# A change to a kernel

A Trainium2 kernel in raw Bass. Each change is traced through the code before it is run; then its result is given, and at the end why.

## The inputs

The reference program's inputs, by name, type and shape:

~~~text
L0_attn_a_x: float32 [4, 256, 256]
L0_attn_a_Wq: float32 [256, 256]
L0_attn_a_bq: float32 [256]
L0_attn_a_Wl: float32 [256, 128]
L0_attn_a_bl: float32 [128]
L0_attn_a_Wk: float32 [128, 256]
L0_attn_a_bk: float32 [256]
L0_attn_a_Wv: float32 [128, 256]
L0_attn_a_bv: float32 [256]
L0_attn_a_Wq2kv: float32 [16, 64]
L0_attn_a_Wkv2h: float32 [64, 16]
L0_attn_a_bkv2h: float32 [16]
L0_attn_a_Wo: float32 [256, 256]
L0_attn_a_bo: float32 [256]
L0_attn_b_wq: float32 [256, 256]
L0_attn_b_wk: float32 [256, 256]
L0_attn_b_wv: float32 [256, 256]
L0_attn_b_wo: float32 [256, 256]
L0_attn_b_inv_freq: float32 [8]
L0_ffn_Wg: float32 [8, 256]
L0_ffn_W1: float32 [896, 256]
L0_ffn_W2: float32 [256, 896]
L0_ffn_W3: float32 [896, 256]
L0_ffn_A1: float32 [8, 32, 256]
L0_ffn_B1: float32 [8, 896, 32]
L0_ffn_A2: float32 [8, 32, 896]
L0_ffn_B2: float32 [8, 256, 32]
L0_ffn_A3: float32 [8, 32, 256]
L0_ffn_B3: float32 [8, 896, 32]
L1_attn_a_Wq: float32 [192, 256]
L1_attn_a_Wk: float32 [192, 256]
L1_attn_a_Wv: float32 [384, 256]
L1_attn_a_Wb: float32 [6, 256]
L1_attn_a_Wa: float32 [6, 256]
L1_attn_a_A_log: float32 [6]
L1_attn_a_dt_bias: float32 [6]
L1_attn_a_conv_wq: float32 [192, 4]
L1_attn_a_conv_wk: float32 [192, 4]
L1_attn_a_conv_wv: float32 [384, 4]
L1_attn_a_Wg: float32 [384, 256]
L1_attn_a_norm_w: float32 [64]
L1_attn_a_Wo: float32 [256, 384]
L1_attn_b_Wqkv_w: float32 [288, 256]
L1_attn_b_Wqkv_b: float32 [288]
L1_attn_b_out_w: float32 [256, 256]
L1_attn_b_out_b: float32 [256]
L1_ffn_proj1: float32 [1024, 256]
L1_ffn_proj1_bias: float32 [1024]
L1_ffn_proj2: float32 [256, 1024]
L1_ffn_proj2_bias: float32 [256]
L1_ffn_gate_w: float32 [256, 8]
~~~

## The kernel

This version passes the check below. Parts that the changes do not touch are left out, as marked.

~~~python
from contextlib import ExitStack
import concourse.bass as bass
from concourse import mybir
F32 = mybir.dt.float32
BF16 = mybir.dt.bfloat16
U32 = mybir.dt.uint32
ALU = mybir.AluOpType
ACT = mybir.ActivationFunctionType
AX = mybir.AxisListType
P = 128
B, T, D = 4, 256, 256
S = 2
NT = T // P
KD = D // P
BANKS, BANK = 8, 512
NEG = -1.0e30
NH, HD = 16, 16
# ... lines 18 to 25 left out
F, E, R, TOPK = 896, 8, 32, 2
FT = F // P
ER = E * R
KER = ER // P
# ... lines 30 to 36 left out
BASE = 16
NBASE = P // BASE
# ... lines 39 to 45 stand in the diff
class Ring:
    def __init__(self):
        self.n = 0
        self.last = [b - BANKS for b in range(BANKS)]
        self.fills = [0] * BANKS
        self.uses = [0] * BANKS
        self.at = {}
# ... lines 53 to 58 left out
    def claim(self, key, fills=1):
        b = self.run.pop(0) if self.run else min(self.lane, key=lambda b: self.last[b])
        self.last[b] = self.n
        self.n += 1
        before = self.uses[b]
        self.uses[b] += 1
        self.at[key] = (b, self.fills[b], before + 1)
        self.fills[b] += fills
        return b, before
    def bank(self, key):
        return self.at[key][0]
    def filled(self, key, fill=1):
# ... lines 71 to 73 left out
def hybrid_kernel(nc, x_in, masks, packs, where, out):
    with ExitStack() as ctx:
# ... lines 76 to 84 left out
        def w3(name, k):
            return w(name).rearrange("p (k n) -> p k n", k=k)
        ident = w("ident")
# ... lines 88 to 93 left out
        sin_t = sb("sin_t", [P, NT, 8])
        cos_t = sb("cos_t", [P, NT, 8])
        trig = sb("trig", [P, 4, NT * 8])
        expA = sb("expA", [P, GH])
        def alternate(make):
            return [make(s) for s in range(S)] * (B // S)
        X = [sb(f"X{s}", [P, NT, D]) for s in range(B)]
        XnT = alternate(lambda s: sb(f"XnT{s}", [P, KD, T]))
        stat = alternate(lambda s: sb(f"stat{s}", [P, NT, 6]))
        mv = alternate(lambda s: sb(f"mv{s}", [P, NT, 2]))
        veps = alternate(lambda s: sb(f"veps{s}", [P, NT]))
        rstd = alternate(lambda s: sb(f"rstd{s}", [P, NT]))
# ... lines 106 to 113 left out
        def part(s, off, shape):
            n = 1
            for d in shape:
                n *= d
            assert off + n <= SCR
            v = scr[s][:, off:off + n]
            if len(shape) == 1:
                return v, off + n
            names = "abcd"[:len(shape)]
            pat = "p (" + " ".join(names) + ") -> p " + " ".join(names)
            return v.rearrange(pat, **{names[i]: shape[i] for i in range(len(shape))}), off + n
        Xn = alternate(lambda s: part(s, 0, [NT, D])[0])
# ... lines 126 to 138 left out
        aT, amT, silu_x, x2T, am2, am2T, am2b = ([] for _ in range(7))
# ... lines 140 to 156 left out
        rot, rtmp, bV, prod, sc, pw = [], [], [], [], [], []
        for s in range(S):
            v, o = part(s, 0, [NT, 2 * NH, HD]); rot.append(v)
            v, o = part(s, o, [NT, HD, NH]); bV.append(v)
            v, o = part(s, o, [NH, NH, HD]); prod.append(v)
            v, _ = part(s, 1536, [2, 2 * NH, HD]); rtmp.append(v)
            v, o = part(s, o, [NT, NH, NH]); sc.append(v)
            v, o = part(s, o, [NT, NH, NH]); pw.append(v)
        bmax = alternate(lambda s: sb(f"bmax{s}", [P, NT, NH]))
        bsum = alternate(lambda s: sb(f"bsum{s}", [P, NT, NH]))
        convT, tokm, gate, kb, bv, KTt, QTt, KbT, QgT, PT = ([] for _ in range(10))
        sqs = []
        kd, kbg, qg, osq, on, onT = ([] for _ in range(6))
# ... lines 170 to 220 left out
        banks = ctx.enter_context(nc.psum_tensor("bank", [P, BANKS * BANK], F32))
        bank = [banks[:, b * BANK:(b + 1) * BANK] for b in range(BANKS)]
# ... lines 223 to 229 left out
        def each(name):
            return [sem(f"{name}{s}") for s in range(S)] * (B // S)
        def nth(s, per, n):
            return s // S * per + n
        full = [sem(f"full{b}") for b in range(BANKS)]
# ... lines 235 to 237 left out
        act_step, dve_step, pool_step = sem("act_step"), sem("dve_step"), sem("pool_step")
        var_ready = each("var_ready")
        rstd_ready = each("rstd_ready")
        xn_ready = each("xn_ready")
# ... lines 242 to 246 left out
        top_exp = each("top_exp")
        onehot_ready = each("onehot_ready")
        am_ready = each("am_ready")
# ... lines 250 to 255 stand in the diff
        tap_ready = each("tap_ready")
        conv_ready = each("conv_ready")
# ... lines 258 to 275 left out
        ring = Ring()
        LAST = [(1, B - 1)]
        def psum(key, *shape):
            v = bank[ring.bank(key)]
            n = 1
            for d in shape:
                n *= d
            v = v[:, 0:n]
            if len(shape) > 1:
                names = "abcd"[:len(shape)]
                v = v.rearrange("p (" + " ".join(names) + ") -> p " + " ".join(names),
                                **{names[i]: shape[i] for i in range(len(shape))})
            return v
        def wait_full(eng, key, fill=1):
            eng.wait_ge(full[ring.bank(key)], ring.filled(key, fill))
        def wait_drained(eng, key):
            eng.wait_ge(drained[ring.bank(key)], ring.drained(key))
        def claim(pe, key, fills=1):
            b, before = ring.claim(key, fills)
            if before:
                pe.wait_ge(drained[b], before)
            return bank[b]
        def drain_of(key):
            return drained[ring.bank(key)]
        def weights_out(eng, k, s, u, b):
# ... lines 301 to 309 left out
            ins.then_inc(drain_of(key), 1)
# ... lines 311 to 335 left out
        def program(stage):
# ... lines 337 to 350 left out
            stream(stage, units(0, 0) + units(0, 1),
                   {5: [("out_in", 0, 0)], 6: [("out_proj", 0, 0), ("norm_x", 1, 0)], 7: [("norm_t", 1, 0)]}, True)
            for other in (("router", 0, 0), ("out_in", 0, 1), ("spread_t", 0, 0), ("top_exp", 0, 0),
# ... lines 354 to 360 stand in the diff
            for other in ffn_in(1, a, 2) + [("norm_t", 6, b)] + ffn_in(1, a, 3) + [("qkv_b", 0, b)] + \
                    half_(1, a, 0) + half_(1, a, 1):
# ... lines 363 to 377 left out
            experts(stage, 0, c, {"f1": [("weights", 0, (d, 1))],
                                  2: [("values", 0, (d, 1)), ("scores", 0, (d, 2))],
                                  "f3": [("values_t", 0, (d, 1))], 3: [("weights", 0, (d, 2))],
                                  "f4": [("values", 0, (d, 2))], 4: [("scores", 0, (d, 3)),  ("values_t", 0, (d, 2))],
                                  5: [("weights", 0, (d, 3))],
# ... lines 383 to 389 stand in the diff
            for other in [("norm_t", 6, d)] + ffn_in(1, c, 2) + [("qkv_b", 0, d)] + ffn_in(1, c, 3):
# ... lines 391 to 395 left out
        def border(stage, a, b):
# ... lines 397 to 402 left out
            for other in [("out_in", 1, a), ("ffn_in", 0, (b, 3)), ("out_proj", 1, a), ("norm_x", 7, a),
                          ("ffn_half", 0, (b, 0)), ("ffn_half", 0, (b, 1)), ("ffn_out", 0, b), ("norm_x", 6, b),
                          ("norm_t", 7, a), ("ffn_in", 1, (a, 0)),
                          ("ffn_in", 1, (a, 1))]:
# ... lines 407 to 424 stand in the diff
            stage("lora", 1, a)
            stage("spread_t", 1, b)
# ... lines 427 to 469 left out
        def token_heads(s):
# ... lines 471 to 481 stand in the diff
            beside["down11"] = [("norm_t", 3, s)]
            return beside
        def experts(stage, k, s, beside):
            def others(slot):
                for b in beside.get(slot, ()):
                    stage(*b)
            for m in range(FT + 2):
                if m < FT and (m or (k == 0 and s % 2 == 0)):
                    stage("x_first", k, (s, m))
                others(f"f{m}")
                if m >= 2:
                    stage("x_second", k, (s, m - 2))
                if weave[0] and m >= 4:
                    summing[0] = True
# ... lines 496 to 507 stand in the diff
            def others(i):
                for b in beside.get(i, ()):
                    stage(*b)
# ... lines 511 to 540 left out
        def nothing(k, s):
# ... lines 542 to 544 left out
        def _(sp):
            for s in range(B):
# ... lines 547 to 552 left out
                sp.dma_start(X[s][:, :, :], x_in[s].rearrange("(a p) d -> p a d", p=P)).then_inc(x_loaded[s], 16)
            for s in range(B - 1):
                sp.wait_ge(x_final[s], 1)
                sp.dma_start(out[s].rearrange("(a p) d -> p a d", p=P), X[s][:, :, :]).then_inc(x_stored, 16)
            for a in range(NT):
                sp.wait_ge(x_final[B - 1], a + 1)
                sp.dma_start(out[B - 1, a * P:(a + 1) * P, :], X[B - 1][:, a, :]).then_inc(x_stored, 16)
            sp.wait_ge(x_stored, 16 * (B - 1 + NT))
        @block.tensor
        def _(pe):
            def mm(o, l, r, start, stop=True):
                return pe.matmul(o, l, r, start=start, stop=stop, skip_group_check=True)
            ones4 = identb[:, :].unsqueeze(1).broadcast_to([P, BANK // P, P])
            def warm(o, n):
                for _ in range(n):
                    mm(o.rearrange("p (c t) -> p c t", c=BANK // P), identb[:, :], ones4, True)
            def transposes(key, src, n, idle=0, ready=None):
                o = claim(pe, key)
                warm(o, idle)
                if ready:
                    pe.wait_ge(*ready)
# ... lines 574 to 576 left out
                last.then_inc(full[ring.bank(key)], 1)
            def group(o, pairs, start=True):
# ... lines 579 to 588 stand in the diff
                    for j in range(i, min(i + per, tiles)):
                        last = group(o[:, (j - i) * T:(j - i + 1) * T],
                                     [(weights(c, j), XnT[s][:, c, :]) for c in range(k)])
                    last.then_inc(full[ring.bank(key + (i // per,))], 1)
            def latent(_, s):
                wait_drained(pe, ("xnT", 0, s))
# ... lines 595 to 600 left out
            def kv(_, s):
# ... lines 602 to 610 left out
            def kv_fold(_, s):
# ... lines 612 to 623 left out
            def qkv_b(_, s):
                wait_drained(pe, ("xnT", 6, s))
# ... lines 626 to 700 left out
            def router(k, s):
# ... lines 702 to 705 left out
                wait_drained(pe, ("xnT", ln, s))
# ... lines 707 to 713 left out
            def spread_t(k, s):
# ... lines 715 to 721 left out
            def spread(k, s):
# ... lines 723 to 730 left out
            def x_first(k, sm):
# ... lines 732 to 735 left out
                c0 = slice(m * P, (m + 1) * P)
# ... lines 737 to 745 left out
            def x_second(k, sm):
# ... lines 747 to 750 left out
                c0 = slice(m * P, (m + 1) * P)
                pe.wait_ge(x2_first[s], nth(s, 2 * FT, k * FT + m + 1))
                if m == 0:
                    pe.wait_ge(am_ready[s], nth(s, 8, 4 * (k + 1)))
# ... lines 755 to 768 stand in the diff
                last.then_inc(full[ring.bank(("down", r, i, a))], 1)
            def down_sum(k, sm):
                s, m = sm
                r = (k, s)
# ... lines 773 to 809 stand in the diff
            def head_out(_, s):
                wait_drained(pe, ("bctxT", s))
# ... lines 812 to 817 left out
            def delta_gate(_, s):
                wait_drained(pe, ("xnT", 4, s))
# ... lines 820 to 831 left out
            def delta_conv(_, si):
                s, i = si
                wqkv = w3("c_wqkv", KD)
                o = claim(pe, ("cv", s, i))
                for j in range(2):
                    c0 = slice((2 * i + j) * P, (2 * i + j + 1) * P)
# ... lines 838 to 848 left out
            def delta_decay(_, s):
# ... lines 850 to 853 left out
                mm(o[:, GH:2 * GH], w("low_strict"), gl[:, 0, :], True).then_inc(full[ring.bank(("gd", s))], 1)
# ... lines 855 to 1011 left out
            def ffn_in(k, si):
# ... lines 1013 to 1016 left out
                wait_drained(pe, ("xnT", 5 + 2 * k, s))
                w1 = w3("f_w1", KD)
                o = claim(pe, ("h", r, i))
                for j in range(2):
                    c0 = slice((2 * i + j) * P, (2 * i + j + 1) * P)
                    last = group(o[:, j * T:(j + 1) * T], [(w1[:, c, c0], XnT[s][:, c, :]) for c in range(KD)])
                last.then_inc(full[ring.bank(("h", r, i))], 1)
            def ffn_half(k, sa):
# ... lines 1025 to 1031 left out
                for m in range(HT1):
                    if a == 0 and m % 2 == 0:
                        wait_drained(pe, ("h", r, m // 2))
# ... lines 1035 to 1041 stand in the diff
                         head_out=head_out, delta_gate=delta_gate, delta_conv=delta_conv, delta_log=nothing, delta_g1=nothing, conv_silu=nothing,
                         delta_qk=nothing, delta_on=nothing,
# ... lines 1044 to 1047 left out
            def stage(name, k, s):
                seq = s if isinstance(s, int) else s[0]
                ring.lane = lanes(name, k, seq)
                table[name](k, s)
            program(stage)
        @block.scalar
        def _(act):
            count = [0]
            def step(ins):
                count[0] += 1
                ins.then_inc(act_step, 1)
                return count[0]
# ... lines 1060 to 1065 stand in the diff
            def latent(_, s):
                key = ("lat", s, 0)
                wait_full(act, key)
                move(key, latT[s][:, :], psum(key, T), ACT.Silu, bias=w("a_bl"))
            def scores(k, su):
                s, u = su
                for j in range(NB):
# ... lines 1073 to 1081 left out
                    ins.then_inc(drain_of(key), 1)
# ... lines 1083 to 1104 left out
            def top_exp_(k, s):
                act.wait_ge(top_diff[s], nth(s, 2, k + 1))
                act.activation(rw[s][:, 2, :], rw[s][:, 3, :], ACT.Exp).then_inc(top_exp[s], 1)
            def spread_t(k, s):
# ... lines 1109 to 1111 left out
            def silu(k, s, i, m):
# ... lines 1113 to 1116 left out
                if n >= SX:
                    i0, m0 = SILUS[n - SX]
                    if i0 == 0:
                        act.wait_ge(x2_first[s], nth(s, 2 * FT, k * FT + m0 + 1))
# ... lines 1121 to 1123 left out
            def x_first(k, sm):
                silu(k, sm[0], 0, sm[1])
# ... lines 1126 to 1138 stand in the diff
                    act.wait_ge(b_in[s], nth(s, NT, a + 1))
                    act.activation(pw[s][:, a], sc[s][:, a], ACT.Exp, scale=HD ** -0.5).then_inc(b_exp[s], 1)
# ... lines 1141 to 1151 left out
            def conv_tap(_, si):
# ... lines 1153 to 1256 left out
            def angles(_, s):
                act.wait_ge(trig_in, 1)
                act.activation(cos_t[:, :, :].rearrange("p a i -> p (a i)"), trig[:, 1, :], ACT.Sin)\
                   .then_inc(trig_out, 1)
# ... lines 1261 to 1267 stand in the diff
                         head_out=nothing, delta_gate=delta_gate, delta_conv=nothing, delta_log=nothing, delta_g1=nothing, conv_silu=conv_silu,
                         delta_qk=nothing, delta_on=nothing,
# ... lines 1270 to 1279 left out
        def _(dve):
            count = [0]
            def step(ins):
                count[0] += 1
                ins.then_inc(dve_step, 1)
            def settle():
                dve.wait_ge(dve_step, count[0])
            def link(ins):
                step(ins)
                settle()
# ... lines 1290 to 1292 left out
            def residual(key, s, n=NT * D):
                settle()
                wait_full(dve, key)
# ... lines 1296 to 1302 stand in the diff
                    step(dve.bn_stats(stat[s][:, a, :], X[s][:, a, :]))
                settle()
                for a in range(NT):
# ... lines 1306 to 1312 stand in the diff
                    if a < NT - 1:
# ... lines 1314 to 1320 stand in the diff
            def queries(k, s, name, scale):
                bq = w(name)
# ... lines 1323 to 1329 left out
                ins.then_inc(drain_of(key), 1)
            def latent(_, s):
                queries(0, s, "a_bq", 64 ** -0.5)
            def kv(_, s):
                for name, dst, bias in (("kT", kT, w("a_bk")), ("vT", vT, w("a_bv"))):
# ... lines 1335 to 1341 left out
                    ins.then_inc(drain_of(key), 1)
            def kv_fold(_, s):
# ... lines 1344 to 1350 left out
                ins.then_inc(drain_of(key), 1)
                key = ("vp", 0, s)
                wait_full(dve, key)
                dve.tensor_copy(Vp[s][:, :, :, 0:HD], psum(key, NT, NB, HD)).then_inc(drain_of(key), 1)
                bias_in("a_bo", s)
            def qkv_b(_, s):
# ... lines 1357 to 1365 left out
                ins.then_inc(drain_of(key), 1)
# ... lines 1367 to 1369 left out
                for j in range(NB):
                    ins = dve.tensor_tensor(Vp[s][:, :, j, 0:HD], o,
# ... lines 1372 to 1374 left out
                ins.then_inc(drain_of(key), 1)
# ... lines 1376 to 1413 left out
            def router(k, s):
# ... lines 1415 to 1417 left out
                dve.tensor_copy(lg[s][:, :, :], psum(key, NT, E)).then_inc(drain_of(key), 1)
# ... lines 1419 to 1436 left out
            def gates(k, s):
                iota = w("iota")
                dve.wait_ge(top_exp[s], nth(s, 2, k + 1))
# ... lines 1440 to 1447 left out
            def spread(k, s):
# ... lines 1449 to 1452 left out
            def spread2(k, s):
                masked(k, s, 1)
            def masked(k, s, i):
                key = ("ex", (k, s), i)
                wait_full(dve, key)
                for j in range(2):
                    dve.tensor_tensor(amT[s][:, i, 2 * j:2 * j + 2, :], aT[s][:, 2 * j:2 * j + 2, :],
                                      psum(key, KER, T), ALU.mult).then_inc(am_ready[s], 1)
                dve.wait_ge(am_ready[s], nth(s, 8, 4 * k + 2 * i + 2))
                dve.sem_inc(drain_of(key), 1)
            def product(k, s, i, m):
# ... lines 1464 to 1467 left out
                dve.tensor_tensor(x2T[s][:, i, m, :], psum(key, 2, T)[:, 1, :], silu_x[s][:, n % SX, :], ALU.mult)\
                   .then_inc(x2_first[s] if i == 0 else drain_of(key), 1)
# ... lines 1470 to 1473 left out
            def down(k, sia):
# ... lines 1475 to 1483 left out
                dve.tensor_tensor(dst[s][:, a].rearrange("p (e r) -> p e r", e=E),
                                  o[:, 1, :].rearrange("p (e r) -> p e r", e=E),
# ... lines 1486 to 1515 stand in the diff
                link(dve.tensor_tensor(prod[s][:, hh], *qk_pairs(s, a, hh), ALU.mult))
                link(dve.tensor_reduce(sc[s][:, a, hh], prod[s][:, hh], AX.X, ALU.add))
# ... lines 1518 to 1522 left out
            def head_mix(_, sah):
                s, a, h = sah
                hh = slice(h * NH // HP, (h + 1) * NH // HP)
# ... lines 1526 to 1532 stand in the diff
                link(dve.tensor_reduce(c[:, hh], prod[s][:, hh], AX.X, ALU.add))
                if h < HP - 1:
                    return
                ins = dve.tensor_tensor(c, c, bcast(bmax[s][:, a], HD), ALU.mult)
# ... lines 1537 to 1542 left out
            def delta_gate(_, s):
# ... lines 1544 to 1548 left out
                dve.tensor_tensor(sm[:, 0], o[:, :, 1, :], w("c_dt").unsqueeze(1).broadcast_to([P, NT, GH]),
                                  ALU.add).then_inc(drain_of(key), 1)
# ... lines 1551 to 1553 left out
            def conv_tap(_, si):
# ... lines 1555 to 1560 left out
                for d in range(1, CONV):
                    for j in range(2):
# ... lines 1563 to 1565 left out
                        ins = dve.scalar_tensor_tensor(
# ... lines 1567 to 1575 left out
                dve.sem_inc(drain_of(key), 1)
# ... lines 1577 to 1600 left out
            def delta_sq(_, s):
# ... lines 1602 to 1608 left out
                dve.tensor_scalar(ss[s][:, :, :], ss[s][:, :, :], L2_EPS, None, ALU.add).then_inc(sq_ready[s], 1)
            def delta_qk(_, s):
# ... lines 1611 to 1617 left out
                for a in range(NT):
                    ins = dve.tensor_tensor(kb[s][:, a, :].rearrange("p (h d) -> p h d", d=DK), tq[:, a, GH:2 * GH],
# ... lines 1620 to 1649 left out
            def delta_diag(_, s):
# ... lines 1651 to 1671 left out
            def delta_expand(_, s):
# ... lines 1673 to 1701 left out
            def delta_o(_, s):
# ... lines 1703 to 1710 left out
                dve.tensor_tensor(on[s][:, 0, :], psum(key, GV), gate[s][:, 0, :], ALU.mult)\
                   .then_inc(drain_of(key), 1)
                for b in range(4):
# ... lines 1714 to 1716 left out
                    dve.tensor_tensor(on[s][:, 1, :].rearrange(hd, d=DV)[:, h, :], psum(key, n, DV),
                                      gate[s][:, 1, :].rearrange(hd, d=DV)[:, h, :], ALU.mult)\
                       .then_inc(drain_of(key), 1)
# ... lines 1720 to 1728 left out
            def ffn_out(k, s):
                if (k, s) in LAST:
                    settle()
                    for a in range(NT):
                        key = ("fy", (k, s), a)
                        wait_full(dve, key)
                        dve.tensor_tensor(X[s][:, a, :], psum(key, NT * D)[:, a * D:(a + 1) * D], X[s][:, a, :],
                                          ALU.add).then_inc(drain_of(key), 1)
# ... lines 1737 to 1743 left out
            def consts(_, s):
                dve.wait_ge(ident_loaded, 16)
                dve.wait_ge(masks_loaded, 16)
                dve.tensor_copy(identb[:, :], ident).then_inc(const_ready, 1)
# ... lines 1748 to 1756 left out
            def angles(_, s):
# ... lines 1758 to 1770 left out
                for i, (quarter, shift) in enumerate(((0.0, 0.0), (0.25, PI2 / 4))):
# ... lines 1772 to 1780 left out
                    plink(dve.tensor_scalar(trig[:, i, :], trig[:, i, :], shift, 3.1415925, ALU.add, ALU.min))
                    ins = dve.tensor_scalar(trig[:, i, :], trig[:, i, :], -3.1415925, None, ALU.max)
# ... lines 1783 to 1789 stand in the diff
                         head_out=head_out, delta_gate=delta_gate, delta_conv=nothing, delta_log=delta_log, delta_g1=nothing, conv_silu=nothing,
# ... lines 1791 to 1794 left out
            for s in range(S):
                dve.memset(Vp[s][:, :, :, HD:HD + 1], 1.0).then_inc(prep, 1)
                dve.memset(Vp[s][:, :, :, HD + 1:PW], 0.0).then_inc(prep, 1)
            program(lambda name, k, s: table[name](k, s))
        @block.gpsimd
        def _(pool):
            def step(ins):
                ins.then_inc(pool_step, 1)
            def power(dst, src, shape):
# ... lines 1804 to 1810 stand in the diff
                    wait_drained(pool, ("gt", s, a))
# ... lines 1812 to 1815 left out
            def delta_g1(_, s):
# ... lines 1817 to 1821 left out
                for a in range(NT):
                    ins = pool.tensor_tensor(GEs[:, :, a, :], w("low_strict").unsqueeze(1).broadcast_to([P, GH, P]),
# ... lines 1824 to 1830 left out
                pool.tensor_copy(picks.rearrange("p j (b c) -> p j b c", c=BASE),
                                 ident.rearrange("p (b j) -> p j b", j=BASE).unsqueeze(3)
                                 .broadcast_to([P, BASE, NBASE, BASE])).then_inc(picks_ready[s], 1)
            def delta_sq(_, s):
# ... lines 1835 to 1839 left out
                for a in range(NT):
                    ins = pool.tensor_tensor(bv[s][:, a, :].rearrange("p (h d) -> p h d", d=DV),
# ... lines 1842 to 1845 left out
                ins.then_inc(bv_ready[s], 1)
            def delta_o(_, s):
# ... lines 1848 to 1854 stand in the diff
                         head_out=nothing, delta_gate=delta_gate, delta_conv=nothing, delta_log=nothing, delta_g1=delta_g1, conv_silu=nothing,
                         delta_qk=nothing, delta_on=nothing,
# ... lines 1857 to 1862 left out
def lay_out(inp):
# ... lines 1864 to 1881 left out
    spread = np.zeros((2 * E, 2, E, R), f)
    for e in range(E):
        spread[e, 0, e] = 1.0
        spread[E + e, 1, e] = 1.0
        spread[e, 1, e] = -1.0
# ... lines 1887 to 1899 left out
    groups = [
        dict(ident=(i == j).astype(f), a_wl=kt(a["L0_attn_a_Wl"]), a_bl=col(a["L0_attn_a_bl"]),
             a_wq=kt(units(a["L0_attn_a_Wq"])), a_bq=col(units(a["L0_attn_a_bq"][None]))),
        dict(own_rows=(i // HD % 2 == j[:, 0:2]).astype(f),
             tri_up=(i <= j).astype(f), low_strict=(i > j).astype(f),
             c_alog=rows(a["L1_attn_a_A_log"]), iota=rows(np.arange(E, dtype=f)),
             inv_freq=rows(a["L0_attn_b_inv_freq"]), tok=np.arange(T, dtype=f).reshape(NT, P).T,
             a_wk=a["L0_attn_a_Wk"], a_bk=col(a["L0_attn_a_bk"]),
             a_wv=a["L0_attn_a_Wv"], a_bv=col(a["L0_attn_a_bv"]), a_kfold=kt(kfold.reshape(D, P)),
             a_vfold=kt(vfold.reshape(D, 64)), a_b2=np.tile(a["L0_attn_a_bkv2h"], P // HD).reshape(P, 1),
             a_wo=kt(a["L0_attn_a_Wo"]), a_bo=rows(a["L0_attn_a_bo"])),
        dict(m_g=kt(a["L0_ffn_Wg"].T),
# ... lines 1912 to 1915 left out
             m_down=kt(np.concatenate([a["L0_ffn_W2"].T, a["L0_ffn_A2"].reshape(ER, F).T], 1)),
             m_b2=kt(a["L0_ffn_B2"].transpose(0, 2, 1).reshape(ER, D))),
        dict(b_wqkv=kt(np.concatenate([a["L0_attn_b_wq"], a["L0_attn_b_wk"], a["L0_attn_b_wv"]], 0).T),
             b_wo=kt(a["L0_attn_b_wo"].T)),
        dict(c_dt=rows(a["L1_attn_a_dt_bias"]), c_norm=rows(a["L1_attn_a_norm_w"]),
             c_conv=conv.reshape(GT, P, CONV).transpose(1, 0, 2).reshape(P, -1),
             c_wqkv=kt(np.concatenate([a["L1_attn_a_Wq"], a["L1_attn_a_Wk"], a["L1_attn_a_Wv"]], 0).T),
             c_wba=kt(np.concatenate([a["L1_attn_a_Wb"], a["L1_attn_a_Wa"]], 0).T),
             c_wg=kt(a["L1_attn_a_Wg"].T), c_wo=kt(a["L1_attn_a_Wo"].T)),
        dict(d_wq=kt(units(qkvw[0:D].T)), d_bq=col(units(qkvb[None, 0:D])), d_wk=kt(kw),
             d_bk=kbias.reshape(P, 1), d_bo=rows(a["L1_attn_b_out_b"]), d_bv=rows(qkvb[D + HD:]), d_wv=kt(qkvw[D + HD:].T), d_wo=kt(a["L1_attn_b_out_w"].T)),
        dict(f_w1=kt(a["L1_ffn_proj1"].T), f_b1=col(a["L1_ffn_proj1_bias"]), f_w2=kt(a["L1_ffn_proj2"].T),
             f_b2=rows(a["L1_ffn_proj2_bias"])),
# ... lines 1929 to 1958 left out
~~~

## The check

Each version is built for the chip and then run in the instruction-level simulator with its race detector on. The run must end, and the outputs must be finite and agree with the reference within bounds. A version can fail by a data race, a semaphore race, a deadlock, NaN or inf, wrong values, a read of memory that it has not written, or a refusal by the build. The simulator fills memory that was never written with NaN and refuses most reads of bytes that still belong to an earlier tile. The race detector takes semaphore waits and drains, with what follows from them, as order. Queue order serves between TensorE's matmuls and transposes, except in the row-tile case below; on another engine it does not order a compute instruction's write after an earlier compute instruction's read, whatever the distance. It also counts as data races, when nothing orders them, two engines on one PSUM bank and 32-partition quadrant, reads included; two matmuls from different row tiles of one tiling mode into one bank and quadrant; and two Pool instructions in which different Q7 cores both read or both write the same 16 partitions, the cores being counted from each operand's start partition. A wait on an engine's compute instruction covers its earlier compute instructions. Most reads of SBUF or PSUM bytes last written under another tensor's name are refused, padding included.

## Change 1, to the kernel above

~~~diff
--- before.py
+++ after.py
@@ -39,7 +39,7 @@
 FIRST = 4
 G_MIN = -200.0
 SERIES = 8
-NORMS = 8
+NORMS = 7
 H1 = 1024
 HT1 = H1 // P
 LN_EPS, L2_EPS, RMS_EPS = 1e-5, 1e-6, 1e-5
@@ -250,6 +250,9 @@
         silu_ready = each("silu_ready")
         x2_first = each("x2_first")
         am2_ready = each("am2_ready")
+        tile_var = each("tile_var")
+        tile_rstd = each("tile_rstd")
+        tile_xn = each("tile_xn")
         b_in = each("b_in")
         b_exp = each("b_exp")
         bctx_ready = each("bctx_ready")
@@ -354,7 +357,9 @@
                           ("out_proj", 0, 1), ("spread", 0, 0), ("spread2", 0, 0), ("gates", 0, 0), ("norm_x", 1, 1)):
                 stage(*other)
             experts(stage, 0, 0, {1: [("norm_t", 1, 1)], 2: [("angles", 0, 0)], 3: [("router", 0, 1), ("top_exp", 0, 1), ("gates", 0, 1)],
-                                  5: [("spread_t", 0, 1)], 6: [("spread", 0, 1), ("spread2", 0, 1)]})
+                                  5: [("spread_t", 0, 1)], 6: [("spread", 0, 1), ("spread2", 0, 1)],
+                                  "down01h": [("lora_t", 0, (0, 0))],
+                                  "down01": [("lora", 0, (0, 0)), ("norm_x", 2, (0, 0))]})
             a, b, c, d = range(4)
             middle(stage, a, b)
             border(stage, a, b)
@@ -383,7 +388,9 @@
                                   "f6": [("values", 0, (d, 3))], 6: [("values_t", 0, (d, 3))],
                                   7: [("out_in", 0, d)], 8: [("out_proj", 0, d), ("norm_x", 1, d)],
                                   "down00": [("norm_t", 1, d), ("router", 0, d), ("top_exp", 0, d), ("gates", 0, d)],
-                                  "down01": [("spread_t", 0, d)], "down10": [("spread", 0, d), ("spread2", 0, d)]})
+                                  "down10": [("spread_t", 0, d)],
+                                  "down01h": [("lora_t", 0, (c, 0)), ("spread", 0, d), ("spread2", 0, d)],
+                                  "down01": [("lora", 0, (c, 0)), ("norm_x", 2, (c, 0))]})
             halves[0] = False
             middle(stage, c, d)
             border(stage, c, d)
@@ -407,18 +414,26 @@
                 stage(*other)
         def middle(stage, a, b):
             weave[0] = True
+            stage("norm_t", 2, (a, 0))
             stage("x_first", 0, (b, 0))
-            stage("lora", 0, a)
-            stage("norm_x", 2, a)
-            experts(stage, 0, b, token_heads(a))
+            stage("lora", 0, (a, 1))
+            stage("norm_x", 2, (a, 1))
+            stage("heads_in", 0, (a, 0))
+            beside = token_heads(a)
+            beside["down11h"] = [("lora_t", 0, (b, 0))]
+            beside["down11"] += [("lora", 0, (b, 0))]
+            experts(stage, 0, b, beside)
             stage("router", 1, a)
-            stage("lora", 0, b)
+            stage("norm_x", 2, (b, 0))
+            stage("lora", 0, (b, 1))
             stage("spread_t", 1, a)
             stage("top_exp", 1, a)
             stage("spread", 1, a)
-            stage("norm_x", 2, b)
+            stage("norm_t", 2, (b, 0))
+            stage("norm_x", 2, (b, 1))
             stage("spread2", 1, a)
             stage("x_first", 1, (a, 0))
+            stage("heads_in", 0, (b, 0))
             stage("gates", 1, a)
             experts(stage, 1, a, token_heads(b))
             stage("router", 1, b)
@@ -471,11 +486,11 @@
             pieces = [("head_scores", 0, (s, a, h)) for a in range(NT) for h in range(HP)] \
                 + [("head_mix", 0, (s, a, h)) for a in range(NT) for h in range(HP)]
             if s % 2 == 0:
-                beside = {"f2": [("norm_t", 2, s)], 2: [("heads_in", 0, s)]}
-                slots = [2, 2, "f3", 3, 3, "f4", 4, 4, "f5", 5, 5, "f6", 6, "f7", 7, 8]
+                beside = {"f2": [("norm_t", 2, (s, 1))], 2: [("heads_in", 0, (s, 1))]}
+                slots = ["f1", "f1", 1, "f2", 2, 2, "f3", 3, 3, "f4", 4, "f5", 5, "f6", 6, 7]
             else:
-                beside = {"f0": [("norm_t", 2, s)], 0: [("heads_in", 0, s)]}
-                slots = [0, "f1", 1, "f2", 2, 2, "f3", 3, "f4", 4, "f5", 5, 5, "f6", 6, 7]
+                beside = {"f1": [("norm_t", 2, (s, 1))], 1: [("heads_in", 0, (s, 1))]}
+                slots = ["f1", 1, "f2", 2, 2, "f3", 3, 3, "f4", 4, "f5", 5, 5, "f6", 6, 7]
             for slot, piece in zip(slots, pieces):
                 beside.setdefault(slot, []).append(piece)
             beside["down10"] = [("head_out_t", 0, s), ("head_out", 0, s), ("norm_x", 3, s)]
@@ -496,12 +511,15 @@
                     for n in range(0 if m == 4 else m - 2, m - 1):
                         stage("down_sum", k, (s, n))
                 others(m)
-            for i in range(TOPK):
-                for a in range(NT):
-                    stage("down", k, (s, i, a))
-                    others(f"down{i}{a}")
+            tiles = [(i, a) for a in range(NT) for i in range(TOPK)] if k == 0 and s % 2 == 0 else \
+                [(i, a) for i in range(TOPK) for a in range(NT)]
+            for i, a in tiles:
+                stage("down_half", k, (s, i, a))
+                others(f"down{i}{a}h")
+                stage("down", k, (s, i, a))
+                others(f"down{i}{a}")
             summing[0] = False
-            stage("lora_t", k, s)
+            stage("lora_t", k, (s, NT - 1) if k == 0 else s)
         def units(k, s):
             return [(k, s, u) for u in range(NU)]
         def stream(stage, todo, beside, ahead=False):
@@ -579,10 +597,21 @@
                 for i, (l, r) in enumerate(pairs):
                     last = mm(o, l, r, start and i == 0, i == len(pairs) - 1)
                 return last
+            def tile_t(key, src, a, n, idle, ready):
+                o = claim(pe, key)
+                warm(o, idle)
+                pe.wait_ge(*ready)
+                for t in range(n):
+                    last = pe.transpose(o[:, t * P:(t + 1) * P], src[:, a, t * P:(t + 1) * P], ident)
+                last.then_inc(full[ring.bank(key)], 1)
             def norm_t(k, s):
+                if k == 2:
+                    s, a = s
+                    tile_t(("xnT", 2, s, a), Xn[s], a, KD, 0, (tile_xn[s], nth(s, 2, a + 1)))
+                    return
                 idle = 13 if (k, s % 2) == (5, 0) else 0
                 transposes(("xnT", k, s), lambda t, a: Xn[s][:, a, t * P:(t + 1) * P], KD,
-                           idle, (xn_ready[s], nth(s, NORMS, k + 1)))
+                           idle, (xn_ready[s], nth(s, NORMS, k + (k < 2))))
             def proj(key, s, weights, tiles, per, k=KD):
                 for i in range(0, tiles, per):
                     o = claim(pe, key + (i // per,))
@@ -755,14 +784,26 @@
                 group(o[:, 0:T], [(b1[:, c, c0], amT[s][:, 1, c, :]) for c in range(KER)], start=False)
                 group(o[:, T:2 * T], [(b3[:, c, c0], amT[s][:, 1, 2 + c, :]) for c in range(KER)],
                       start=False).then_inc(full[ring.bank(("x", r, m))], 1)
+            summed = set()
+            def down_half(k, sia):
+                s, i, a = sia
+                r = (k, s)
+                wd = w3("m_down", FT)
+                if i == 0 and (r, 0, a) in summed:
+                    return
+                o = claim(pe, ("down", r, i, a))
+                for m in range(FT // 2):
+                    if i == 1 and a == 0:
+                        wait_drained(pe, ("x", r, m))
+                    mm(o[:, :], x2T[s][:, i, m, a * P:(a + 1) * P], wd[:, m, :], m == 0, False)
             def down(k, sia):
                 s, i, a = sia
                 r = (k, s)
                 wd = w3("m_down", FT)
-                if ("down", r, i, a) in ring.at:
+                if (r, 0, a) in summed and i == 0:
                     return
-                o = claim(pe, ("down", r, i, a))
-                for m in range(FT):
+                o = bank[ring.bank(("down", r, i, a))]
+                for m in range(FT // 2, FT):
                     if i == 1 and a == 0:
                         wait_drained(pe, ("x", r, m))
                     last = mm(o[:, :], x2T[s][:, i, m, a * P:(a + 1) * P], wd[:, m, :], m == 0, m == FT - 1)
@@ -773,37 +814,45 @@
                 wd = w3("m_down", FT)
                 pe.wait_ge(x2_first[s], nth(s, 2 * FT, k * FT + m + 1))
                 for a in range(NT):
+                    summed.add((r, 0, a))
                     o = claim(pe, ("down", r, 0, a)) if m == 0 else bank[ring.bank(("down", r, 0, a))]
                     last = mm(o[:, :], x2T[s][:, 0, m, a * P:(a + 1) * P], wd[:, m, :], m == 0, m == FT - 1)
                     if m == FT - 1:
                         last.then_inc(full[ring.bank(("down", r, 0, a))], 1)
             def lora_t(k, s):
+                if k == 0:
+                    s, a = s
+                    tile_t(("am2T", (k, s), a), am2[s], a, KER, 4 * a, (am2_ready[s], nth(s, 3, a + 1)))
+                    return
                 r = (k, s)
                 transposes(("am2T", r), lambda t, a: am2[s][:, a, t * P:(t + 1) * P], KER,
-                           4, (am2_ready[s], nth(s, 2, k + 1)))
+                           4, (am2_ready[s], nth(s, 3, 3)))
             def lora(k, s):
+                b2 = w3("m_b2", KER)
+                if k == 0:
+                    s, a = s
+                    wait_drained(pe, ("am2T", (k, s), a))
+                    o = claim(pe, ("lora2", (k, s), a))
+                    group(o[:, 0:D], [(am2T[s][:, c, a * P:(a + 1) * P], b2[:, c, :]) for c in range(KER)])\
+                        .then_inc(full[ring.bank(("lora2", (k, s), a))], 1)
+                    return
                 r = (k, s)
                 wait_drained(pe, ("am2T", r))
-                b2 = w3("m_b2", KER)
                 o = claim(pe, ("lora2", r))
                 for a in range(NT):
                     last = group(o[:, a * D:(a + 1) * D],
                                  [(am2T[s][:, c, a * P:(a + 1) * P], b2[:, c, :]) for c in range(KER)])
                 last.then_inc(full[ring.bank(("lora2", r))], 1)
-            def heads_in(_, s):
-                wait_drained(pe, ("xnT", 2, s))
-                if s == 0:
+            def heads_in(_, sa):
+                s, a = sa
+                wait_drained(pe, ("xnT", 2, s, a))
+                if (s, a) == (0, 0):
                     pe.wait_ge(loaded[3], 16)
                 wqkv = w3("b_wqkv", KD)
-                for a in range(NT):
-                    o = claim(pe, ("bqk", s, a))
-                    group(o[:, :], [(XnT[s][:, c, a * P:(a + 1) * P], wqkv[:, c, 0:2 * D]) for c in range(KD)])\
-                        .then_inc(full[ring.bank(("bqk", s, a))], 1)
-                o = claim(pe, ("bv", s))
-                for a in range(NT):
-                    last = group(o[:, a * D:(a + 1) * D],
-                                 [(XnT[s][:, c, a * P:(a + 1) * P], wqkv[:, c, 2 * D:3 * D]) for c in range(KD)])
-                last.then_inc(full[ring.bank(("bv", s))], 1)
+                for name, c0, n in (("bqk", 0, 2 * D), ("bv", 2 * D, D)):
+                    o = claim(pe, (name, s, a))
+                    group(o[:, 0:n], [(XnT[s][:, c, a * P:(a + 1) * P], wqkv[:, c, c0:c0 + n]) for c in range(KD)])\
+                        .then_inc(full[ring.bank((name, s, a))], 1)
             def head_out_t(_, s):
                 pe.wait_ge(bctx_ready[s], nth(s, 1, 1))
                 transposes(("bctxT", s), lambda t, a: ctxn[s][:, a, t * P:(t + 1) * P], KD)
@@ -1035,7 +1084,7 @@
                     last = mm(o[:, a * D:(a + 1) * D], HT[s][:, m, a * P:(a + 1) * P], w2[:, m, :], m == 0, m == HT1 - 1)
                 if a == NT - 1 or r in LAST:
                     last.then_inc(full[ring.bank(key)], 1)
-            table = dict(spread2=nothing, delta_sq=nothing, consts=nothing, top_exp=nothing, ffn_half=ffn_half, delta_expand=nothing, delta_diag=nothing, conv_tap=nothing, gates=nothing, down_sum=down_sum, angles=nothing, norm_x=nothing, norm_t=norm_t, latent=latent, kv=kv, kv_fold=kv_fold,
+            table = dict(down_half=down_half, spread2=nothing, delta_sq=nothing, consts=nothing, top_exp=nothing, ffn_half=ffn_half, delta_expand=nothing, delta_diag=nothing, conv_tap=nothing, gates=nothing, down_sum=down_sum, angles=nothing, norm_x=nothing, norm_t=norm_t, latent=latent, kv=kv, kv_fold=kv_fold,
                          scores=scores, weights=weights, values=values, values_t=values_t, out_in=out_in, out_proj=out_proj, router=router, spread_t=spread_t, spread=spread, x_first=x_first,
                          x_second=x_second, down=down, lora_t=lora_t, lora=lora,
                          heads_in=heads_in, head_scores=nothing, head_mix=nothing, head_out_t=head_out_t,
@@ -1060,6 +1109,12 @@
             def move(key, dst, src, func=ACT.Copy, **kw):
                 act.activation(dst, src, func, **kw).then_inc(drain_of(key), 1)
             def norm_t(k, s):
+                if k == 2:
+                    s, a = s
+                    key = ("xnT", k, s, a)
+                    wait_full(act, key)
+                    move(key, XnT[s][:, :, a * P:(a + 1) * P], psum(key, KD, P))
+                    return
                 key = ("xnT", k, s)
                 wait_full(act, key)
                 move(key, XnT[s][:, :, :], psum(key, KD, T))
@@ -1126,13 +1181,20 @@
             def x_second(k, sm):
                 silu(k, sm[0], 1, sm[1])
             def lora_t(k, s):
+                if k == 0:
+                    s, a = s
+                    key = ("am2T", (k, s), a)
+                    wait_full(act, key)
+                    move(key, am2T[s][:, :, a * P:(a + 1) * P], psum(key, KER, P))
+                    return
                 key = ("am2T", (k, s))
                 wait_full(act, key)
                 move(key, am2T[s][:, :, :], psum(key, KER, T))
-            def heads_in(_, s):
-                key = ("bv", s)
+            def heads_in(_, sa):
+                s, a = sa
+                key = ("bv", s, a)
                 wait_full(act, key)
-                move(key, bV[s][:, :, :, :].rearrange("p a d h -> p a h d"), psum(key, NT, NH, HD))
+                move(key, bV[s][:, a].rearrange("p d h -> p h d"), psum(key, NH, HD))
             def head_scores(_, sah):
                 s, a, h = sah
                 if h == HP - 1:
@@ -1261,7 +1323,7 @@
                 act.activation(sin_t[:, :, :].rearrange("p a i -> p (a i)"), trig[:, 0, :], ACT.Sin)\
                    .then_inc(trig_out, 1)
                 act.activation(expA[:, :], w("c_alog"), ACT.Exp).then_inc(trig_out, 1)
-            table = dict(spread2=nothing, delta_sq=nothing, consts=nothing, top_exp=top_exp_, ffn_half=nothing, delta_expand=nothing, delta_diag=nothing, conv_tap=conv_tap, gates=nothing, down_sum=nothing, angles=angles, norm_x=nothing, norm_t=norm_t, latent=latent, kv=nothing, kv_fold=nothing,
+            table = dict(down_half=nothing, spread2=nothing, delta_sq=nothing, consts=nothing, top_exp=top_exp_, ffn_half=nothing, delta_expand=nothing, delta_diag=nothing, conv_tap=conv_tap, gates=nothing, down_sum=nothing, angles=angles, norm_x=nothing, norm_t=norm_t, latent=latent, kv=nothing, kv_fold=nothing,
                          scores=scores, weights=weights, values=values, values_t=nothing, out_in=out_in, out_proj=nothing, router=router, spread_t=spread_t, spread=nothing, x_first=x_first,
                          x_second=x_second, down=nothing, lora_t=lora_t, lora=nothing,
                          heads_in=heads_in, head_scores=head_scores, head_mix=nothing, head_out_t=head_out_t,
@@ -1296,7 +1358,18 @@
                 xf = X[s][:, :, :].rearrange("p a d -> p (a d)")
                 dve.tensor_tensor(xf, psum(key, n), xf, ALU.add).then_inc(drain_of(key), 1)
                 wait_drained(dve, key)
+            def tile_norm(s, a):
+                link(dve.bn_stats(stat[s][:, a, :], X[s][:, a, :]))
+                link(dve.bn_aggr(mv[s][:, a, :], stat[s][:, a, :]))
+                dve.tensor_scalar(veps[s][:, a:a + 1], mv[s][:, a, 1:2], LN_EPS, None, ALU.add)\
+                   .then_inc(tile_var[s], 1)
+                dve.wait_ge(tile_rstd[s], nth(s, 2, a + 1))
+                dve.tensor_scalar(Xn[s][:, a, :], X[s][:, a, :], mv[s][:, a, 0:1], rstd[s][:, a:a + 1],
+                                  ALU.subtract, ALU.mult).then_inc(tile_xn[s], 1)
             def norm_x(k, s):
+                if k == 2:
+                    tile_norm(*s)
+                    return
                 if k == 0:
                     dve.wait_ge(x_loaded[s], 16)
                 for a in range(NT):
@@ -1306,7 +1379,7 @@
                     step(dve.bn_aggr(mv[s][:, a, :], stat[s][:, a, :]))
                 settle()
                 dve.tensor_scalar(veps[s][:, :], mv[s][:, :, 1], LN_EPS, None, ALU.add).then_inc(var_ready[s], 1)
-                dve.wait_ge(rstd_ready[s], nth(s, NORMS, k + 1))
+                dve.wait_ge(rstd_ready[s], nth(s, NORMS, k + (k < 2)))
                 for a in range(NT):
                     ins = dve.tensor_scalar(Xn[s][:, a, :], X[s][:, a, :], mv[s][:, a, 0:1],
                                             rstd[s][:, a:a + 1], ALU.subtract, ALU.mult)
@@ -1314,7 +1387,7 @@
                         link(ins)
                 ins.then_inc(xn_ready[s], 1)
                 if k > 4:
-                    dve.wait_ge(xn_ready[s], nth(s, NORMS, k + 1))
+                    dve.wait_ge(xn_ready[s], nth(s, NORMS, k + (k < 2)))
                     if s == 0:
                         dve.wait_ge(loaded[5 if k == 6 else 6], 16)
                     bias_in("d_bo" if k == 6 else "f_b2", s)
@@ -1486,30 +1559,42 @@
                                   bcast(onehotw[s][:, a, i, :], R), ALU.mult).then_inc(drain_of(key), 1)
                 wait_drained(dve, key)
             def lora_t(k, s):
-                r = (k, s)
+                if k == 0:
+                    s, a = s
+                    dve.tensor_tensor(am2[s][:, a, :], am2[s][:, a, :], am2b[s][:, a, :], ALU.add)\
+                       .then_inc(am2_ready[s], 1)
+                    return
                 dve.tensor_tensor(am2[s][:, :, :], am2[s][:, :, :], am2b[s][:, :, :], ALU.add)\
                    .then_inc(am2_ready[s], 1)
             def lora(k, s):
+                if k == 0:
+                    s, a = s
+                    key = ("lora2", (k, s), a)
+                    settle()
+                    wait_full(dve, key)
+                    dve.tensor_tensor(X[s][:, a, :], psum(key, D), X[s][:, a, :], ALU.add).then_inc(drain_of(key), 1)
+                    wait_drained(dve, key)
+                    return
                 residual(("lora2", (k, s)), s)
-            def heads_in(_, s):
+            def heads_in(_, sa):
+                s, a = sa
                 dve.wait_ge(trig_out, 3)
-                for a in range(NT):
-                    key = ("bqk", s, a)
-                    wait_full(dve, key)
-                    o = psum(key, 2 * NH, 8, 2)
-                    for i, tab in enumerate((cos_t, sin_t)):
-                        for j in range(2):
-                            t = rtmp[s][:, i, :, :].rearrange("p h (j d) -> p h j d", j=2)
-                            ins = dve.tensor_tensor(t[:, :, j, :], o[:, :, :, j],
-                                                    tab[:, a, :].unsqueeze(1).broadcast_to([P, 2 * NH, 8]), ALU.mult)
-                            if i * 2 + j < 3:
-                                link(ins)
-                    ins.then_inc(drain_of(key), 1)
-                    wait_drained(dve, key)
-                    c, q = rtmp[s][:, 0], rtmp[s][:, 1]
-                    step(dve.tensor_tensor(rot[s][:, a, :, 0:8], c[:, :, 0:8], q[:, :, 8:16], ALU.subtract))
-                    step(dve.tensor_tensor(rot[s][:, a, :, 8:16], q[:, :, 0:8], c[:, :, 8:16], ALU.add))
-                    settle()
+                key = ("bqk", s, a)
+                wait_full(dve, key)
+                o = psum(key, 2 * NH, 8, 2)
+                for i, tab in enumerate((cos_t, sin_t)):
+                    for j in range(2):
+                        t = rtmp[s][:, i, :, :].rearrange("p h (j d) -> p h j d", j=2)
+                        ins = dve.tensor_tensor(t[:, :, j, :], o[:, :, :, j],
+                                                tab[:, a, :].unsqueeze(1).broadcast_to([P, 2 * NH, 8]), ALU.mult)
+                        if i * 2 + j < 3:
+                            link(ins)
+                ins.then_inc(drain_of(key), 1)
+                wait_drained(dve, key)
+                c, q = rtmp[s][:, 0], rtmp[s][:, 1]
+                step(dve.tensor_tensor(rot[s][:, a, :, 0:8], c[:, :, 0:8], q[:, :, 8:16], ALU.subtract))
+                step(dve.tensor_tensor(rot[s][:, a, :, 8:16], q[:, :, 0:8], c[:, :, 8:16], ALU.add))
+                settle()
             def head_scores(_, sah):
                 s, a, h = sah
                 hh = slice(h * NH // HP, (h + 1) * NH // HP)
@@ -1526,7 +1611,7 @@
                 c = ctxn[s][:, a, :].rearrange("p (h d) -> p h d", h=NH)
                 if h == 0:
                     dve.wait_ge(b_exp[s], nth(s, NT, a + 1))
-                    wait_drained(dve, ("bv", s))
+                    wait_drained(dve, ("bv", s, a))
                     link(dve.tensor_reduce(bsum[s][:, a], pw[s][:, a], AX.X, ALU.add))
                     link(dve.reciprocal(bmax[s][:, a], bsum[s][:, a]))
                 link(dve.tensor_tensor(prod[s][:, hh], *pv_pairs(s, a, hh), ALU.mult))
@@ -1783,7 +1868,7 @@
                     if i == 0:
                         plink(ins)
                 ins.then_inc(trig_in, 1)
-            table = dict(spread2=spread2, delta_sq=delta_sq, consts=consts, top_exp=nothing, ffn_half=nothing, delta_expand=delta_expand, delta_diag=delta_diag, conv_tap=conv_tap, gates=gates, down_sum=nothing, angles=angles, norm_x=norm_x, norm_t=nothing, latent=latent, kv=kv, kv_fold=kv_fold,
+            table = dict(down_half=nothing, spread2=spread2, delta_sq=delta_sq, consts=consts, top_exp=nothing, ffn_half=nothing, delta_expand=delta_expand, delta_diag=delta_diag, conv_tap=conv_tap, gates=gates, down_sum=nothing, angles=angles, norm_x=norm_x, norm_t=nothing, latent=latent, kv=kv, kv_fold=kv_fold,
                          scores=scores, weights=weights, values=values, values_t=values_t, out_in=nothing, out_proj=out_proj, router=router, spread_t=nothing, spread=spread, x_first=x_first,
                          x_second=x_second, down=down, lora_t=lora_t, lora=lora,
                          heads_in=heads_in, head_scores=head_scores, head_mix=head_mix, head_out_t=nothing,
@@ -1804,7 +1889,12 @@
                 return pool.tensor_tensor(dst, src, half[:, 0:1].broadcast_to(shape) if len(shape) == 2 else
                                           half[:, 0:1].unsqueeze(1).broadcast_to(shape), ALU.pow)
             def norm_x(k, s):
-                pool.wait_ge(var_ready[s], nth(s, NORMS, k + 1))
+                if k == 2:
+                    s, a = s
+                    pool.wait_ge(tile_var[s], nth(s, 2, a + 1))
+                    power(rstd[s][:, a:a + 1], veps[s][:, a:a + 1], [P, 1]).then_inc(tile_rstd[s], 1)
+                    return
+                pool.wait_ge(var_ready[s], nth(s, NORMS, k + (k < 2)))
                 power(rstd[s][:, :], veps[s][:, :], [P, NT]).then_inc(rstd_ready[s], 1)
             def delta_gate(_, s):
                 for a in range(NT):
@@ -1848,7 +1938,7 @@
                 pool.wait_ge(orms_in[s], nth(s, 1, 1))
                 power(rv[s][:, :, :].rearrange("p a h -> p (a h)"), rr[s][:, :, :].rearrange("p a h -> p (a h)"),
                       [P, NT * GH]).then_inc(orms[s], 1)
-            table = dict(spread2=nothing, delta_sq=delta_sq, consts=nothing, top_exp=nothing, ffn_half=nothing, delta_expand=nothing, delta_diag=nothing, conv_tap=nothing, gates=nothing, down_sum=nothing, angles=nothing, norm_x=norm_x, norm_t=nothing, latent=nothing, kv=nothing, kv_fold=nothing,
+            table = dict(down_half=nothing, spread2=nothing, delta_sq=delta_sq, consts=nothing, top_exp=nothing, ffn_half=nothing, delta_expand=nothing, delta_diag=nothing, conv_tap=nothing, gates=nothing, down_sum=nothing, angles=nothing, norm_x=norm_x, norm_t=nothing, latent=nothing, kv=nothing, kv_fold=nothing,
                          scores=nothing, weights=nothing, values=nothing, values_t=nothing, out_in=nothing, out_proj=nothing, router=nothing, spread_t=nothing, spread=nothing, x_first=nothing,
                          x_second=nothing, down=nothing, lora_t=nothing, lora=nothing,
                          heads_in=nothing, head_scores=nothing, head_mix=nothing, head_out_t=nothing,
~~~

### Trace

1. The hunks, in diff order.
   - `NORMS` 8→7. New semaphores `tile_var`, `tile_rstd`, `tile_xn`.
   - Schedule of the first `experts`, and of `experts(stage, 0, c, ...)`: slots `"down01h"` and `"down01"` now hold `lora_t`, `lora` and `norm_x 2` of tile 0.
   - `middle`: the norm before the heads, `lora` and `heads_in` are split into tiles.
   - `token_heads`: tile-1 `norm_t`/`heads_in`, and new slots for the head pieces.
   - `experts`: `down_half` then `down`; tile order changed for k = 0, even s; the final `lora_t` takes `(s, NT - 1)` for k = 0.
   - PE: `tile_t`, `norm_t`, `down_half`/`down` (m 0..2 and 3..6), `summed`, `lora_t`, `lora`, `heads_in` with keys `("bv", s, a)`; tables.
   - ACT: per-tile moves into `XnT`, `am2T`, `bV`.
   - DVE: `tile_norm`, per-tile `lora_t`, `lora`, `heads_in`; `head_mix` waits on `("bv", s, a)`.
   - Pool: per-tile `power` into `rstd`.

2. Do the norm counts still match? With k = 2 off the old semaphores, `k + (k < 2)` gives 1, 2 for k = 0, 1 and 3..7 for k = 3..7. That is seven increments per sequence, and `nth(s, 7, n)` adds 7 for s = 2, 3. The tile semaphores get two increments per sequence: waits are 1, 2 for s = 0, 1 and 3, 4 for s = 2, 3. These agree.

3. Does `am2_ready` match? DVE increments it for k = 0 at a = 0 and 1, then once for k = 1. PE waits for `nth(s, 3, a + 1)`, then `nth(s, 3, 3)`. For s = 2 the values are 4, 5, 6. These agree.

4. Is tile 0 of `am2` complete when added? For k = 0 and even s, the list `for a in range(NT) for i in range(TOPK)` gives (0,0), (1,0), (0,1), (1,1). Slot `"down01h"` follows (1,0), so both halves of tile 0 are there. For odd s the order is (0,0), (0,1), (1,0), (1,1), and `"down11h"` also follows (1,0). DVE's `down` ends with `wait_drained(dve, key)`, so the add on DVE follows its inputs. This closes.

5. Does the split `down` accumulate correctly? `down_half` starts with `m == 0` and stops nothing. `down` runs m = 3..6 on `bank[ring.bank(...)]` with start false, and the last one stops and is followed by `full`. The x waits for i = 1, a = 0 cover m = 0..2 and then 3..6, before any use at (1,1). For summed sequences both stages return at i = 0, and `down_sum` fills the bank with all seven. Other claims between the halves land in banks chosen by `lanes`, whose lines are left out, including how it treats `down_half`. Re-claiming the open bank would wait on a drain that cannot come, but no printed line shows that.

6. Is `lora` of tile 0 ordered? PE waits `wait_drained(pe, ("am2T", (k, s), a))`, ACT drains after `wait_full`, and DVE waits full before adding into `X[s][:, a, :]`. It then waits its own drain before `bn_stats`. `link` orders stats, aggregate and veps. Pool raises `tile_rstd` after `tile_var`, and DVE waits for it before writing `Xn`. This closes.

7. Where do the buffers of the heads lie? `Xn = alternate(lambda s: part(s, 0, [NT, D])[0])` is `scr[s]` elements 0..511: tile 0 at 0..255, tile 1 at 256..511. The list of head buffers begins `v, o = part(s, 0, [NT, 2 * NH, HD]); rot.append(v)`, which is 2·32·16 = 1024 elements from 0: tile 0 at 0..511, tile 1 at 512..1023. `bV` is 1024..1535 and `rtmp` 1536..2559. So `rot[s][:, 0]` covers the whole of `Xn[s]`, both tiles. Is `Xn` dead when `rot` tile 0 is written?

8. Order before the change: `norm_t 2` for the whole sequence, then `heads_in`, whose PE matmuls waited for `("xnT", 2, s)` drained. DVE's `rot` write waited on a `full` that followed both tiles' transposes. The overlay was therefore covered.

9. Order after, in `middle(stage, 0, 1)`: `norm_t 2 (0, 0)`, `x_first`, `lora 0 (0, 1)`, `norm_x 2 (0, 1)`, `heads_in 0 (0, 0)`, then `experts(0, 1, beside)`. In `token_heads(0)`, s is even, so `"f2": [("norm_t", 2, (s, 1))]`: tile 1's transpose comes at m = 2 of those experts.
   - DVE: `tile_norm(0, 1)` writes `Xn[0][:, 1, :]` at 256..511 and increments `tile_xn` to 2. The next stage is `heads_in (0, 0)`: `dve.wait_ge(trig_out, 3)`, `wait_full(dve, ("bqk", 0, 0))`, multiplies into `rtmp`, `wait_drained` of the same key, then `step(dve.tensor_tensor(rot[s][:, a, :, 0:8], ...))` and the `8:16` half. With a = 0 these cover 0..511, including all of `Xn` tile 1.
   - PE: `heads_in (0, 0)` fills `("bqk", 0, 0)` and `("bv", 0, 0)`, then x_first m = 1 and other work, then `tile_t(("xnT", 2, 0, 1), ...)`, which transposes `Xn[0][:, 1, ...]` after `tile_xn` reaches 2.

10. Could any wait put the `rot` write after that read? The only PE signal DVE takes there is `full` of `("bqk", 0, 0)`, raised before the transpose on the PE queue, so it says nothing of later PE work. `drained` of that key is DVE's own increment. `trig_out` comes from ACT in an early stage. In the other direction, PE's only printed wait on DVE for this tile, `tile_xn` ≥ 2, comes before the `rot` writes. Intervening bank waits could at most put the transpose after the overwrite, which would still destroy its data. No printed line puts the write after the read. The Trainium skill's overview page says engines run in parallel with their own instruction streams and meet only through semaphores, and that unsynchronised access to the same memory is a real hazard.

11. Does the rest repeat it? For b: `norm_x 2 (b, 1)`, then `heads_in 0 (b, 0)`, then `experts(1, a, token_heads(b))` with `"f1": [("norm_t", 2, (s, 1))]`. The overlap in `scr[1]` is the same, and it recurs for c and d. Later, `heads_in (s, 1)` writes 512..1023 and touches no `Xn`.

12. Remaining new accesses. ACT writes `XnT[s][:, :, 128:256]` while PE may read columns 0..127: disjoint. `bV[s][:, a]` is ACT-written per tile, and `head_mix` waits on `("bv", s, a)`. `rtmp` shares 1536..2559 with `prod`. For odd s, slot 1 lists `heads_in (s, 1)` while the first piece sits in `"f1"`, so a tile-0 `head_scores` writes `prod` between the two `heads_in`. Every `prod` access there is DVE with `link`, and `rtmp` is finished after `settle()`. That closes.

13. Weighing: the counts and split accumulations agree; the lane choice is unseen. The overlay of `rot` tile 0 on the unread `Xn` tile 1 is unordered on every schedule, first in `middle(0, 1)`. The values transposed may also be wrong, but the race detector should flag the pair of accesses first. The forecast is a data race between DVE's `rot` write and PE's transpose read.

Verdict before the run: it fails with a data race (chance of passing: 4 in 100).

### Result

The version failed with a data race.

~~~text
RaceCondition: Single-core race (core 0)
READ(scr0) without proper synchronization with prior op WRITE(scr0) which is DVE instruction #234, but this READ is only synchronized with DVE instructions through #229.
Prior Instruction I-8073 : DVE TensorTensor wait:S[drained7]>=13 out=[dt.float32@scr0_set:[[7360, 128], [16, 32], [1, 8]]] in=[dt.float32@scr0_set+1536:[[7360, 128], [16, 32], [1, 8]], dt.float32@scr0_set+2056:[[7360, 128], [16, 32], [1, 8]]] op=AluOpType.subtract  update:S[dve_step]++1
Current Instruction I-837 :  PE Matmult wait:S[tile_xn0]>=2 out=[dt.float32@bank_set+2560:[[4096, 128], [1, 128]]] in=[dt.float32@pack0_set:[[899, 128], [1, 128]], dt.float32@scr0_set+256:[[7360, 128], [1, 128]]] start_tensor_calc=True stop_tensor_calc=True is_transpose=True tile_size=(128, 128) tile_position=(0, 0) 
~~~

## Trying a fix

Steps 7 to 10 found this. DVE #234 is the `subtract` into `rot[0][:, 0]` (elements 0 to 511); PE's I-837 transposes `scr0_set+256`, `Xn` tile 1, with `tile_xn0`>=2 covering DVE only through #229. Tile 1 needs bytes unwritten until its transpose; `rot` tile 1 supplies them.

~~~diff
--- before.py
+++ after.py
@@ -124,4 +124,5 @@
             return v.rearrange(pat, **{names[i]: shape[i] for i in range(len(shape))}), off + n
         Xn = alternate(lambda s: part(s, 0, [NT, D])[0])
+        Xn_tiles = alternate(lambda s: part(s, 0, [NT, 2 * D])[0])
         kT, vT, QT, KpT, latT, pvs, prob, probT, ctxn, ctxT = ([] for _ in range(10))
         for s in range(S):
@@ -608,5 +609,5 @@
                 if k == 2:
                     s, a = s
-                    tile_t(("xnT", 2, s, a), Xn[s], a, KD, 0, (tile_xn[s], nth(s, 2, a + 1)))
+                    tile_t(("xnT", 2, s, a), Xn_tiles[s], a, KD, 0, (tile_xn[s], nth(s, 2, a + 1)))
                     return
                 idle = 13 if (k, s % 2) == (5, 0) else 0
@@ -1365,5 +1366,5 @@
                    .then_inc(tile_var[s], 1)
                 dve.wait_ge(tile_rstd[s], nth(s, 2, a + 1))
-                dve.tensor_scalar(Xn[s][:, a, :], X[s][:, a, :], mv[s][:, a, 0:1], rstd[s][:, a:a + 1],
+                dve.tensor_scalar(Xn_tiles[s][:, a, 0:D], X[s][:, a, :], mv[s][:, a, 0:1], rstd[s][:, a:a + 1],
                                   ALU.subtract, ALU.mult).then_inc(tile_xn[s], 1)
             def norm_x(k, s):
~~~

Tile 1 now lies at 512 to 767, inside `rot` tile 1. `heads_in (s, 0)` and the early tile-0 pieces miss it; `heads_in (s, 1)` overwrites it only after the transpose, ACT's move, PE's matmul and `full`. All four sequences use the view, and no count or space total changes. A left-out buffer at 512 to 767 is a small risk, since the experts of that sequence have finished. A later lane or overlay fault, hidden by this first race, weighs more. Chance of passing: 80 in 100.

The patched version passed the check.

The pass confirms that `Xn` tile 1 at 512 to 767 stays intact until its transpose, and that nothing left out collides there in this schedule; the patched version was not run on a chip. This is a cure: it adds no wait and keeps every split and slot of the change. `sc` tile 1, at 5888 to 6143, looks like another place for the tile, though its `head_scores` lines are partly left out.

## Why change 1 failed

The passing kernel has the same overlay, but its `heads_in` waited for `("xnT", 2, s)`, hence for both tiles' transposes.

Rule: a write over bytes that another engine still has to read needs a semaphore path from that read, or other bytes. The Trainium skill's overview says engines meet only through semaphores and unsynchronised access is a real hazard. A chip could transpose `rot` data (not run).

The trace in hindsight. Steps 7 to 10 decided it. The message lists the write as the prior one, which fits step 10's remark that the transpose might come after the overwrite. Step 5 left the lanes of `down_half` open on left-out lines; the patched version keeps that split and passes the check, so that doubt is settled there. Step 12 closed `prod` against `rtmp` with some `head_scores` and `head_mix` lines left out; the same pass found no race. Step 11's repeats on other sequences were not reached by the failing run; the patched version runs them from the moved tile and passes.

To carry over. When a whole-sequence stage is split into tiles, recheck each scratch overlay: a first-tile write may cover a later tile's input that the old whole-stage wait protected.
